# A change to a kernel

A Trainium2 kernel in raw Bass. Each change is traced through the code before it is run; then its result is given, and at the end why.

## The inputs

From the reference program:

~~~python
kernel_name = 'mk_gnn_resnorm_d2_gnn_r16_25a2c8'
~~~

The reference program's inputs, by name, type and shape:

~~~text
x: float32 [3125, 256]
src: int32 [103125]
dst: int32 [103125]
L0_gnn_Wq: float32 [256, 256]
L0_gnn_bq: float32 [256]
L0_gnn_Wk: float32 [256, 256]
L0_gnn_bk: float32 [256]
L0_gnn_Wv: float32 [256, 256]
L0_gnn_bv: float32 [256]
L0_gnn_Wp: float32 [256, 256]
L0_gnn_bp: float32 [256]
L0_gnn_ln_g: float32 [256]
L0_gnn_ln_b: float32 [256]
L0_gnn_W1: float32 [1024, 256]
L0_gnn_b1: float32 [1024]
L0_gnn_W2: float32 [256, 1024]
L0_gnn_b2: float32 [256]
L1_gnn_W_s: float32 [256, 256]
L1_gnn_W_t: float32 [256, 256]
L1_gnn_W_attn: float32 [1, 256]
L1_gnn_W_fc: float32 [256, 256]
L1_gnn_b_fc: float32 [256]
~~~

## The kernel

This version passes the check below. Parts that the changes do not touch are left out, as marked.

~~~python
from contextlib import ExitStack
import numpy as np
import concourse.bass as bass
from concourse import mybir
ALU = mybir.AluOpType
ACT = mybir.ActivationFunctionType
AX = mybir.AxisListType.X
F32 = mybir.dt.float32
BF16 = mybir.dt.bfloat16
I32 = mybir.dt.int32
I16 = mybir.dt.int16
P = 128
N_NODES = 3125
C = 256
H = 8
HD = C // H
FF = 4 * C
KC = C // P
NF = FF // P
E_DRAWN = 50000
N_EDGES = 2 * E_DRAWN + N_NODES
W = -(-N_NODES // P)
NP = W * P
FAKE = NP - 1
T = -(-N_EDGES // P)
TB = -(-T // P)
TPAD = TB * P
WN = N_NODES // W
G = 30
S = 10
THIRDS = G // S
PAIRS = G // 2
SLOTS = S // 2
FLIGHT = 5
AHEAD = 9
RING = 3
R = 2 * RING
HALVES = G // R
BLOCKS = -(-T // G)
PARTS = 3
PIECE = G // PARTS
SPAN = 2 * R
LOOKED = THIRDS * SPAN
# ... lines 44 to 54 stand in the diff
FAR_NODE = 100000.0
SPREAD = 60.0
assert W % NB == 0 and TPAD >= T + 2 * G and G == THIRDS * S and WN * W == N_NODES and VISITS > W * BLOCKS + 2
def build(nc, io):
    ctx = ExitStack()
    with ctx:
        def sb(name, shape, dt=F32):
            return ctx.enter_context(nc.sbuf_tensor("sb_" + name, shape, dt))
        def psum(name, shape, dt=F32):
            return ctx.enter_context(nc.psum_tensor("ps_" + name, shape, dt))
        def sem(name):
            return ctx.enter_context(nc.semaphore(name))
        def dram(name, shape, dt=F32):
# ... lines 68 to 79 stand in the diff
        iota_w = sb("iota_w", [P, P])
# ... lines 81 to 83 left out
        n_tab = sb("n_tab", [P, VISITS])
# ... lines 85 to 89 left out
        wqkv = sb("wqkv", [P, KC, 3 * C])
        wp = sb("wp", [P, KC, C])
        w1 = sb("w1", [P, KC, FF])
        w2 = sb("w2", [P, NF, C])
# ... lines 94 to 99 left out
        bfc = sb("bfc", [P, C])
# ... lines 101 to 108 stand in the diff
        src_hib = sb("src_hib", [P, TPAD], BF16)
        src_lob = sb("src_lob", [P, TPAD], BF16)
        e_all = sb("e_all", [P, TPAD])
        ring = sb("ring", [P, W, C])
# ... lines 113 to 120 stand in the diff
        dst_rows = early[:, 0:TPAD].bitcast(I32).rearrange("p (b e) -> p b e", b=TB)
# ... lines 122 to 129 left out
        past = early[0:W, visit_at:visit_at + VISITS]
# ... lines 131 to 136 left out
        wf = sb("wf", [1, 5, W])
# ... lines 138 to 144 stand in the diff
        drow = bits[:, 0:HALVES].bitcast(I16)
        away = bits[:, HALVES]
        lo_t = bits[:, 0:THIRDS]
        hi_g = bits[:, THIRDS:5].rearrange("p b j e -> p (b j e)")[:, 0:THIRDS * R * 3 * W].rearrange("p (c n) -> p c n", c=THIRDS)
        dst_g = sb("dst_g", [P, G])
        ex_g = sb("ex_g", [P, LOOKED])
        onehot = sb("onehot", [P, R, P])
# ... lines 152 to 161 stand in the diff
        xw, xm = xwm[:, 0], xwm[:, 1]
        xwm_flat = xwm[:].rearrange("p b s c -> p (b s c)")
        xs = msg[:].rearrange("p j c -> p (j c)")[:, 0:NB * C].rearrange("p (s c) -> p s c", s=NB)
        h0 = xm
        hn = sb("hn", [P, NB, C])
# ... lines 167 to 182 left out
        x1_rows = tr[:, 1].rearrange("p k n -> p (k n)")
        lo_row = msg[:].rearrange("p j c -> p (j c)")[:, 0:THIRDS * R * P // 2].bitcast(BF16).rearrange("p (c n) -> p c n", c=THIRDS)
        def slots_in(region, n):
            return region[:, 0:R * n].rearrange("p (j c) -> p j c", j=R)
# ... lines 187 to 195 stand in the diff
        hots_t = [xwm_flat[:, 0:G * P // 2].bitcast(BF16).rearrange("p (j n) -> p j n", j=G),
                  parts_f[:, kv_at:kv_at + G * P // 2].bitcast(BF16).rearrange("p (j n) -> p j n", j=G)]
# ... lines 198 to 204 stand in the diff
        denom = sb("denom", [P, 3, W])
# ... lines 206 to 210 left out
        px = psum("px", [P, 6, 512])
# ... lines 212 to 220 left out
        tables = sem("tables")
# ... lines 222 to 225 left out
        node_in = [sem(f"node_in{L}") for L in range(2)]
# ... lines 227 to 229 left out
        x1_row_in = sem("x1_row_in")
# ... lines 231 to 239 left out
        split_v = sem("split_v")
# ... lines 241 to 244 left out
        pool_seen = sem("pool_seen")
        slots_free = [sem(f"slots_free{L}") for L in range(3)]
# ... lines 247 to 252 left out
        expd = [sem(f"expd{L}") for L in range(2)]
# ... lines 254 to 264 left out
        na = sem("na")
        nt = sem("nt")
        npl = sem("npl")
# ... lines 268 to 273 stand in the diff
        t_ready = sem("t_ready")
        zs = sem("zs")
# ... lines 276 to 284 left out
        dpe = sem("dpe")
        fv = sem("fv")
        dsplit = sem("dsplit")
        sp_seen, act_seen = sem("sp_seen"), sem("act_seen")
        dve_seen = sem("dve_seen")
# ... lines 290 to 292 left out
        x_out = [sem(f"x_out{c}") for c in range(THIRDS)]
        x_in = [sem(f"x_in{c}") for c in range(THIRDS)]
        x1_back = [sem(f"x1_back{i}") for i in range(NB)]
# ... lines 296 to 328 left out
        FIELDS = {"tile": (0, T - 1), "node": (1, N_NODES - WN), "parity": (2, 1)}
# ... lines 330 to 342 left out
        def last_visit(eng):
            return eng.value_load(vtot[0:1, 1:2], min_val=W - 1, max_val=VISITS - 2)
        def visit_before(eng):
            return eng.value_load(vtot[0:1, 2:3], min_val=W - 2, max_val=VISITS - 3)
        def flight(p):
            return 2 * (p % RING), 2 * (p % RING) + 1
        def places(p):
            return slice(2 * (p % RING), 2 * (p % RING) + 2)
        def landed(eng, L, total, v, p):
            eng.wait_ge(gathered[p], (v + total) * 32 + 32 if L else v * 32 + 32)
        def pair(p):
            return slice(2 * (p % FLIGHT), 2 * (p % FLIGHT) + 2)
# ... lines 355 to 362 left out
        def proj_slots(p):
            return (proj_kept if streamed(p) else proj_narrow)[chunk(p)][:, in_half(p), :]
# ... lines 365 to 367 left out
        GATHERED = [[p for p in range(PAIRS) if not streamed(p) and chunk(p) == c] for c in range(THIRDS)]
        EARLY = (PAIRS + 1) // 2
        def flat(ap):
            return ap.rearrange("p o c -> p (o c)")
        def steps(names):
            return {n: i + 1 for i, n in enumerate(names)}
        def batch_steps(names):
            out, n = {}, 0
            for name in names:
                if name.endswith("*"):
                    for i in range(NB):
                        n += 1
                        out[name[:-1], i] = n
                else:
                    n += 1
# ... lines 383 to 389 stand in the diff
        DGS = steps(["shift", "dst", "gathered", "streamed"])
# ... lines 391 to 395 left out
        GTS = steps(["aggT", "y"])
# ... lines 397 to 403 stand in the diff
        late = px[:, 5, 0:C]
        tbank = [pa, pn]
        spare = parts[:].rearrange("p w a c -> p (w a c)").bitcast(F32)
# ... lines 407 to 413 stand in the diff
        block_ends = spare[0:NBLK, small_at:small_at + 2]
        block_diag = spare[0:NBLK, small_at + 2:small_at + 2 + 2 * NBLK].rearrange("p (a k) -> p a k", a=2)
# ... lines 416 to 426 left out
        hi_ex = spare_b[:, hi_at + 2 * G * W:hi_at + 5 * G * W].rearrange("p (a n j) -> p a n j", a=3, j=G)
        ex_parts = spare_b[:, hi_at + 5 * G * W:hi_at + 5 * G * W + 3 * G].rearrange("p (a j) -> p a j", a=3)
# ... lines 429 to 440 stand in the diff
                sp.dma_start(dst_ap, src_ap).then_inc(s_graph, 16)
# ... lines 442 to 453 left out
            for c in range(THIRDS):
                sp.sem_inc(x_out[c], 1)
# ... lines 456 to 462 stand in the diff
                def rows(tile, h):
# ... lines 464 to 471 stand in the diff
                        sp.sem_inc(sp_seen, 1)
                def features_out(v, tile, c):
                    fetched(v, STREAMED[c])
# ... lines 475 to 481 stand in the diff
                    sp.sem_inc(sp_seen, 1)
                    sp.wait_ge(y_stored, v * 16 + 1)
                    sp.sem_inc(sp_seen, 1)
                    sp.dma_start(y_rows[bass.ds(node, P), :], y_stage).then_inc(y_stored, 16)
                fetch, value = visit_registers(sp, f"sp{L}", "tile", "node", "parity")
                fetch(0)
                tile, node, parity = value()
# ... lines 489 to 554 left out
            sp.wait_ge(y_stored, total * 16 + 1)
            sp.sem_inc(sp_seen, 1)
            load_sums(0)
            def store_rows(it):
# ... lines 559 to 567 stand in the diff
                sp.sem_inc(sp_seen, 1)
                sp.dma_start(part_rows[bass.ds(it * (NB * P), NB * P), :, :].rearrange("(s p) a c -> p s (a c)", p=P),
                             parts[:, 0:NB].rearrange("p s a c -> p s (a c)")).then_inc(part_out, 16)
# ... lines 571 to 577 stand in the diff
                sp.wait_ge(nv, it * NV + NVS["h", NB - 1] + 1)
                sp.sem_inc(sp_seen, 1)
                load_sums(it + 1)
                sp.wait_ge(nv, it * NV + NVS["xs", NB - 1] + 1)
                sp.sem_inc(sp_seen, 1)
# ... lines 583 to 593 left out
            for c in range(THIRDS):
                sp.wait_ge(x_out[c], total * 16 + 1)
                sp.sem_inc(sp_seen, 1)
            sp.wait_ge(slots_free[1], total * PAIRS + PAIRS)
# ... lines 598 to 604 stand in the diff
            def low_rows(tile):
                sp.dma_start(lo_row, lo_rows[bass.ds(tile, LOOKED), :].rearrange("(c j) e -> c (j e)", c=THIRDS)[:, 0:R * P].partition_broadcast(P)).then_inc(lo_in, 16)
            def indices(tile, c):
                at, n = 2 * GATHERED[c][0], 2 * len(GATHERED[c])
# ... lines 609 to 615 stand in the diff
                sp.sem_inc(sp_seen, 1)
                sp.wait_ge(out_stored, v * 16 + 1)
                sp.sem_inc(sp_seen, 1)
                sp.dma_start(io["out"][bass.ds(node, WN), :], out_stage[0:WN, :]).then_inc(out_stored, 16)
            fetch, value = visit_registers(sp, "sp2", "tile")
            fetch(0)
            tile, = value()
            for c in (0, 1):
                indices(tile, c)
            low_rows(tile)
            features(0)
            sp.wait_ge(fv, FVS["den0"])
            for c in range(THIRDS):
# ... lines 629 to 637 left out
            def visit(v, earlier=None):
                fetch(v + 1)
                after, = value()
# ... lines 641 to 674 left out
        def _(pool):
# ... lines 676 to 680 left out
            total = visit_count(pool)
            def gather_pair(L, p, out, rows, done):
                for i in (0, 1):
                    pool.indirect_dma_start(
                        out=out[:, i, :], out_offset=None, in_=rows,
                        in_offset=bass.IndirectOffsetOnAxis(ap=idx[:, 2 * p + i:2 * p + i + 1], axis=0)).then_inc(done, 16)
# ... lines 687 to 692 stand in the diff
                        if p % SLOTS == 0:
# ... lines 694 to 696 left out
            def gathers_proj():
                with pool.Fori(0, total) as v:
# ... lines 699 to 704 stand in the diff
                        gather_pair(1, p, proj_slots(p), proj_rows if streamed(p) else narrow_rows, gathered[p])
# ... lines 706 to 748 left out
        def _(pe):
# ... lines 750 to 761 left out
            with pe.Fori(0, W // NB) as it:
                for s in range(NB):
# ... lines 764 to 768 left out
                    for k in range(KC):
                        mm = pe.matmul(px[:, b + 1, 0:C], xt[:, s, k, :], wqkv[:, k, 2 * C:3 * C], start=(k == 0), stop=(k == KC - 1))
                    mm.then_inc(xt_used, 1)
            pe.wait_ge(s_small, 16 * len(SMALL))
# ... lines 773 to 779 stand in the diff
                    pe.wait_ge(hot_t[L], v * HALVES + p // RING + 2)
# ... lines 781 to 791 stand in the diff
                pe.wait_ge(hot[0], v * PAIRS + p + 4)
                pe.wait_ge(slots_free[0], v * PAIRS + p + 1 + PAIRS)
# ... lines 794 to 797 left out
                into = pa if p < EARLY else px[:, FLIGHT]
                for i, j in enumerate(flight(p)):
                    mm = pe.matmul(into[:, 0:C + H], onehot[:, j, :], sums_in[:, 2 * (p % FLIGHT) + i, :], start=(p % EARLY == 0 and i == 0), stop=True,
# ... lines 801 to 811 left out
            def sums_projected(v):
                pe.wait_ge(wp_act, v * 2 + 2)
                for c in range(KC):
                    mm = pe.matmul(pn[:, C:2 * C], tr[:, 0, c, :], wp[:, c, :], start=(c == 0), stop=(c == KC - 1))
                mm.then_inc(wp_pe, 1)
            fetch, value = visit_registers(pe, "pe0", "parity")
            def visits(v, earlier=None, last=False):
                parity, = value()
                for p in range(PAIRS):
                    if not last and p + AHEAD == PAIRS:
                        fetch(v + 1)
# ... lines 823 to 831 stand in the diff
                        sums_transposed(earlier)
                    if earlier is not None and p == 11:
                        sums_projected(earlier)
            pe.wait_ge(q_ready, 1)
# ... lines 836 to 842 stand in the diff
            visits(last_visit(pe), visit_before(pe), last=True)
            sums_transposed(last_visit(pe))
            sums_projected(last_visit(pe))
            def transposed(bank, rows_s):
                for c in range(KC):
                    mm = pe.transpose(bank[:, c * P:(c + 1) * P], rows_s[:, c * P:(c + 1) * P], ident[:])
                mm.then_inc(nt, 1)
            with pe.Fori(0, W // NB) as it:
# ... lines 851 to 886 left out
                for s in range(NB):
                    after_act("x1T", s)
                    if s >= 4:
                        pe.wait_ge(ndot, it * NB + (s - 4) + 2)
                    for c in range(KC):
                        mm = pe.matmul(px[:, s % 4, :], tr[:, s, c, :], wst[:, c, :], start=(c == 0), stop=(c == KC - 1))
                    mm.then_inc(nt, 1)
# ... lines 894 to 927 stand in the diff
                    pe.wait_ge(gathered_x[p], v * 32 + 32)
                elif p == STREAMED[chunk(p)][0]:
                    pe.wait_ge(x_in[chunk(p)], v * 16 + 16)
                into = pa[:, 0:C] if p < EARLY else late
                for i in (0, 1):
                    mm = pe.matmul(into, weights[:, 2 * p + i, :], x_slots(p)[:, i, :], start=(i == 0 and p % EARLY == 0), stop=True,
# ... lines 934 to 977 left out
        def _(act):
# ... lines 979 to 1001 left out
            def node_distances(L, v, h):
                act.wait_ge(drow_in[L][h], v * 16 + 16)
                act.wait_ge(expd[L], v * PAIRS + (h + 1) * RING)
                act.sem_inc(act_seen, 1)
                act.activation(hots_t[L][:, half(h), :], drow[:, h], ACT.Abs, bias=nn_tab[:, bass.ds(v, 1)]).then_inc(far[L], 1)
            def node_onehots(L, v, h):
                act.wait_ge(far[L], v * HALVES + h + 2)
                act.activation(hots_t[L][:, half(h), :], hots_t[L][:, half(h), :], ACT.Relu, bias=1.0, scale=-1.0).then_inc(hot_t[L], 1)
# ... lines 1010 to 1078 left out
            def after_pe(it, name, s=None):
                act.wait_ge(nt, it * NT + NTS[name if s is None else (name, s)])
# ... lines 1081 to 1085 left out
            def batch(it, last=False):
# ... lines 1087 to 1091 left out
                for s in range(NB):
# ... lines 1093 to 1095 left out
                    for f in range(NF):
                        ins = act.activation(hid[:, s % 2, f, :], px[:, 2 * (s % 2) + f // 4, (f % 4) * P:(f % 4 + 1) * P], ACT.Gelu, bias=b1[:, f:f + 1])
                    ins.then_inc(na, 1)
                after_dve(it, "mv1", NB - 1)
                act.activation(rstd[:, 0, :], mv[:, :, 1], ACT.Sqrt, bias=eps[:, 0:1]).then_inc(na, 1)
                for s in range(NB):
                    after_pe(it, "x1T", s)
# ... lines 1103 to 1131 stand in the diff
            with act.Fori(0, total) as v:
                act.wait_ge(gt, v * GT + GTS["aggT"])
                act.copy(tr[:, 0], pn[:, 0:C].rearrange("p (k n) -> p k n", k=KC)).then_inc(ga, 1)
# ... lines 1135 to 1137 left out
        def _(dve):
            dve.sem_inc(qkv_out, 1)
            dve.memset(eps[:], EPS).then_inc(tables, 1)
# ... lines 1141 to 1147 stand in the diff
            dve.tensor_reduce(tile_lo[:], dst_rows, AX, ALU.min).then_inc(tables, 1)
            dve.tensor_reduce(tile_hi[:], dst_rows, AX, ALU.max).then_inc(tables, 1)
            dve.wait_ge(tables, 4)
# ... lines 1151 to 1161 left out
            dve.tensor_copy(src_f[:], src_i[:]).then_inc(tables, 1)
            dve.wait_ge(tables, 10)
            dve.tensor_scalar(dst_i[:], src_i[:], 7, None, ALU.arith_shift_right).then_inc(tables, 1)
            dve.wait_ge(tables, 12)
# ... lines 1166 to 1178 stand in the diff
                ins.then_inc(tables, 1)
                dve.wait_ge(tables, n)
# ... lines 1181 to 1242 left out
            def split(rows, width, base, stored):
                dve.wait_ge(part_out, stored * 16 + 1)
                dve.sem_inc(dve_seen, 1)
                for a in range(3):
                    dve.tensor_copy(parts[:, 0:NB, a, 0:width], rows).then_inc(split_v, 1)
                    dve.wait_ge(split_v, base + (2 * a + 1))
                    if a < 2:
                        dve.tensor_tensor(rows, rows, parts[:, 0:NB, a, 0:width], ALU.subtract).then_inc(split_v, 1)
                        dve.wait_ge(split_v, base + (2 * a + 2))
# ... lines 1252 to 1268 left out
            total = visit_count(dve)
            dve.sem_inc(summed, FLIGHT)
            dve.sem_inc(opened, 1)
            dve.sem_inc(mul1, FLIGHT)
            dve.sem_inc(slots_free[0], PAIRS)
            dve.sem_inc(slots_free[1], PAIRS)
# ... lines 1275 to 1281 stand in the diff
                dve.wait_ge(expd[0], v * PAIRS + p + 1 + PAIRS)
                landed(dve, 0, total, v, p)
# ... lines 1284 to 1343 left out
            for step in FINISH:
                finish(last_visit(dve), step)
# ... lines 1346 to 1352 stand in the diff
                for s in range(NB):
                    if n:
                        dve.wait_ge(nv, at(it, "xs", s))
                    dve.bn_stats(stats[:, s], rows[s]).then_inc(nv, 1)
# ... lines 1357 to 1372 left out
            def batch(it, last=False):
# ... lines 1374 to 1378 left out
                dve.wait_ge(x1_in, it * 16 + 1)
                for s in range(NB):
                    dve.tensor_scalar(hn[:, s], xs[:, s], mv[:, s, 0:1], rstd[:, 1, s:s + 1], ALU.subtract, ALU.mult).then_inc(nv, 1)
# ... lines 1382 to 1396 stand in the diff
            batch(W // NB - 1, last=True)
            dve.wait_ge(na, (W // NB) * NA)
# ... lines 1399 to 1403 left out
            def weighed(v, step):
                def done(name):
                    dve.wait_ge(dsplit, v * len(DS) + DS[name])
                if step == "high":
                    t0 = visit_value(dve, "tile", v)
# ... lines 1409 to 1416 left out
                if step in ("left1", "left2"):
                    a = int(step[-1])
                    done(f"part{a - 1}")
# ... lines 1420 to 1468 stand in the diff
                some = e_all[:, bass.ds(t0, G)]
                dve.tensor_tensor(some, some, dots[:, 2], ALU.add).then_inc(zs, 1)
                dve.wait_ge(zs, at("added"))
                dve.sem_inc(dve_seen, 1)
# ... lines 1473 to 1483 left out
            dve.tensor_reduce(rng[:, 0:1], e_all[:, 0:T], AX, ALU.max).then_inc(ev, 1)
# ... lines 1485 to 1491 stand in the diff
            dve.tensor_tensor(dots[:, 1, 0:1], rng_all[:, 0:1], rng_all[:, 1:2], ALU.add).then_inc(ev, 1)
            dve.wait_ge(ev, 3)
            dve.tensor_scalar(slow_i[:], dots[0:1, 1, 0:1], SPREAD, None, ALU.is_gt).then_inc(ev, 1)
# ... lines 1495 to 1499 left out
            count, pen, masked, m_edge = dots[:, 2, 0:1], stage[:, 0:2].rearrange("p j c -> p (j c)")[:, 0:T], \
# ... lines 1501 to 1591 left out
                def at(name):
                    return v * GV + GVS[name]
# ... lines 1594 to 1707 left out
~~~

## The check

Each version is built for the chip and then run in the instruction-level simulator with its race detector on. The run must end, and the outputs must be finite and agree with the reference within bounds. A version can fail by a data race, a semaphore race, a deadlock, NaN or inf, wrong values, a read of memory that it has not written, or a refusal by the build. The simulator fills memory that was never written with NaN and refuses most reads of bytes that still belong to an earlier tile.

## Change 1, to the kernel above

~~~diff
--- before.py
+++ after.py
@@ -44,11 +44,12 @@
 STREAM = (R, R, R)
 VISITS = 678
 LOW = 512
-CW = C + 2
-ROW = CW + C
+ROW = 2 * C
 NB = 5
 EPS = 1e-5
 SLOPE = 0.2
+EVEN = (1.0 + SLOPE) / 2.0
+ODD = (1.0 - SLOPE) / 2.0
 CLIP = 10.0 * float(HD) ** 0.5
 SCORE_SCALE = 1.0 / float(HD) ** 0.5
 FAR = 3.0e38
@@ -68,12 +69,12 @@
             return nc.dram_tensor(name, shape, dt, kind="Internal").ap()
         kv_rows = dram("kv_rows", [NP, 2 * C])
         proj_rows = dram("proj_rows", [NP, ROW])
-        narrow_rows = dram("narrow_rows", [NP, CW])
+        narrow_rows = dram("narrow_rows", [NP, C])
         lo_rows = dram("lo_rows", [TPAD, P], BF16)
         x_edges = dram("x_edges", [P, TPAD * C])
         feat_rows = dram("feat_rows", [NP, C])
         dst_short = dram("dst_short", [TPAD, P], I16)
-        part_rows = dram("part_rows", [NP, 3, CW], BF16)
+        part_rows = dram("part_rows", [NP, 3, C], BF16)
         y_rows = dram("y_rows", [NP, C])
         iota = sb("iota", [P, P])
         iota_b = sb("iota_b", [P, P], BF16)
@@ -101,8 +102,7 @@
         lng = sb("lng", [P, KC])
         lnb = sb("lnb", [P, KC])
         attn = sb("attn", [P, C])
-        attn_lo = sb("attn_lo", [P, C])
-        attn_hi = sb("attn_hi", [P, C])
+        attn_sign = sb("attn_sign", [P, C])
         eps = sb("eps", [P, 1])
         ndst_f = sb("ndst_f", [P, TPAD])
         src_f = sb("src_f", [P, TPAD])
@@ -113,8 +113,8 @@
         wide = sb("wide", [P, 2 * NB, C + H])
         x1 = ring[:]
         y_batch = wide[:, 0:NB, 0:C]
-        target = wide[:, NB:2 * NB, 0:CW]
-        parts = sb("parts", [P, W, 3, CW], BF16)
+        target = wide[:, NB:2 * NB, 0:C]
+        parts = sb("parts", [P, W, 3, C], BF16)
         visit_parts = parts[:, NB:NB + 2]
         ring_flat = ring[:].rearrange("p w c -> p (w c)")
         early = ring_flat
@@ -138,7 +138,7 @@
         cols = sb("cols", [W, 2])
         vtab = sb("vtab", [1, 3 * VISITS], I32)
         vtot = sb("vtot", [1, 3], I32)
-        slots = sb("slots", [P, 2 * R * CW])
+        slots = sb("slots", [P, 2 * R * C])
         stage = slots[:, 0:6 * 2 * C].rearrange("p (j c) -> p j c", j=6)
         idx = sb("idx", [P, G], I32)
         bits = sb("bits", [P, HALVES + 1, R, P], BF16)
@@ -152,10 +152,11 @@
         prod = sb("prod", [P, 3, 2 * C])
         score = sb("score", [P, FLIGHT, 2, H])
         msg = sb("msg", [P, R, C + H])
-        zbuf = wide[:, :, 0:CW]
+        zbuf = wide[:, :, 0:C]
         sums_in = wide
+        unread = onehot[:].rearrange("p j e -> p (j e)").bitcast(BF16).rearrange("p (j c) -> p j c", j=R)
         dots = sb("dots", [P, 3, G])
-        low_dots = sb("low_dots", [P, 2, G])
+        lines = sb("lines", [P, G])
         den = sb("den", [P, 3, H])
         agg = sb("agg", [P, C + H])
         xwm = sb("xwm", [P, 2, NB, C])
@@ -187,9 +188,9 @@
         def of(weights):
             return weights[:].rearrange("p k n -> p (k n)")
         proj_kept = [slots_in(ring_flat[:, 0:R * ROW], ROW), slots_in(ring_flat[:, R * ROW:2 * R * ROW], ROW), slots_in(slots, ROW)]
-        proj_narrow = [slots_in(of(w1), CW), slots_in(of(w2), CW), slots_in(xwm_flat, CW)]
+        proj_narrow = [slots_in(of(w1), C), slots_in(of(w2), C), slots_in(xwm_flat, C)]
         parts_f = parts[:].rearrange("p w a c -> p (w a c)").bitcast(F32)
-        kv_at = (NB + 2) * 3 * CW // 2 + 11
+        kv_at = (NB + 2) * 3 * C // 2 + 11
         kv_rooms = [ring_flat[:, 0:6 * 4 * C], slots[:, 0:3 * 4 * C], parts_f[:, kv_at:kv_at + 6 * 4 * C]]
         kv_pairs = [room[:, i * 4 * C:(i + 1) * 4 * C].rearrange("p (j c) -> p j c", j=2) for room, n in zip(kv_rooms, (6, 3, 6)) for i in range(n)]
         assert len(kv_pairs) == PAIRS
@@ -198,7 +199,7 @@
         x_streamed = [slots_in(slots, C), slots_in(slots[:, R * C:2 * R * C], C), slots_in(of(w1), C)]
         x_gathered = [slots_in(of(w2), C), slots_in(xwm_flat, C), slots_in(of(wqkv), C)]
         hid = stage[:, 0:4, :].rearrange("p (b f) n -> p b (f n)", b=2).rearrange("p b (f n) -> p b f n", n=P)
-        row = wqkv[:].rearrange("p k n -> p (k n)")[:, 0:NB * CW].rearrange("p (s c) -> p s c", s=NB)
+        row = wqkv[:].rearrange("p k n -> p (k n)")[:, 0:NB * C].rearrange("p (s c) -> p s c", s=NB)
         stats = sb("stats", [P, NB, 6])
         mv = sb("mv", [P, NB, 2])
         rstd = sb("rstd", [P, 2, NB])
@@ -268,6 +269,8 @@
         x1_in = sem("x1_in")
         na0 = sem("na0")
         ndot = sem("ndot")
+        lined = sem("lined")
+        attended = sem("attended")
         wp_pe = sem("wp_pe")
         wp_act = sem("wp_act")
         proj_stored = sem("proj_stored")
@@ -383,7 +386,7 @@
                     out[name] = n
             return out, n
         NVS, NV = batch_steps(["st0*", "mv0*", "rs0", "h*", "xs*", "st1*", "mv1*", "rs1", "x1*"])
-        NAS, NA = batch_steps(["hT*", "hid*", "sqrt1", "x1T*", "rows*"])
+        NAS, NA = batch_steps(["hT*", "hid*", "sqrt1", "x1T*"])
         NTS, NT = batch_steps(["hT*", "hid0", "hid1", "mlp0", "hid2", "mlp1", "hid3", "mlp2", "hid4", "mlp3", "mlp4", "x1T*", "proj*"])
         NPS, NPL = batch_steps(["xy", "xm", "xr", "xrb"])
         NDS = steps(["acc", "shift", "den0", "den1", "den2", "agg"])
@@ -397,7 +400,7 @@
         GT = len(GTS)
         FVS = steps(["iota", "dsum", "den0", "den1", "den2", "recip0", "rest0", "recip1", "rest1", "recip2", "lane", "hi", *(f"feat{i}" for i in range(NB))])
         SPLITS = 5
-        ZS = steps(["dots", "low", "masked", "kept", "added"])
+        ZS = steps(["dst", "above", "inside", "both", "masked", "kept", "added"])
         DS = steps(["ex", "part0", "left1", "part1", "left2", "part2"])
         feats = ring
         weights = parts[:].rearrange("p w a c -> p (w a c)").bitcast(F32)[:, 0:G * P].rearrange("p (j n) -> p j n", j=G)
@@ -407,7 +410,7 @@
         node_max = spare[:, 0:NP]
         node_max_all = spare[:, NP:2 * NP]
         spare_b = parts[:].rearrange("p w a c -> p (w a c)")
-        free_at, NBLK = (NB + 2) * 3 * CW // 2 + P, BLOCKS * PARTS
+        free_at, NBLK = (NB + 2) * 3 * C // 2 + P, BLOCKS * PARTS
         ones = spare[:, free_at - P:free_at]
         block_rows = spare[0:NBLK, free_at:free_at + PIECE * P].bitcast(I32)
         small_at = free_at + PIECE * P
@@ -429,12 +432,12 @@
         ex_at = -(-(hi_at + 5 * G * W + 3 * G) // 32) * 16
         ex_v, kept, left0, left1, left2 = [spare[:, ex_at + i * G:ex_at + (i + 1) * G] for i in range(5)]
         lefts = [left0, left1, left2]
-        assert ex_at + 5 * G <= W * 3 * CW // 2
+        assert ex_at + 5 * G <= W * 3 * C // 2
         GRAPH = [(src_i[:], io["src"]), (dst_i[:], io["dst"]), (dst_rows, io["dst_r"].rearrange("(b p) e -> p b e", p=P)),
                  (src_rows, io["src_r"].rearrange("(b p) e -> p b e", p=P)),
                  (block_rows, io["dst_r"][0:BLOCKS * G, :].rearrange("(k t) e -> k (t e)", t=PIECE))]
         GRAPH_ALL = 16 * len(GRAPH)
-        TABLES = {"blocks": 24, "linked": 54, "past": 56, "read": 57}
+        TABLES = {"blocks": 23, "linked": 53, "past": 55, "read": 56}
         @block.sync
         def _(sp):
             for dst_ap, src_ap in GRAPH:
@@ -456,7 +459,6 @@
             sp.wait_ge(vtab_done, 1)
             total = visit_count(sp)
             def edge_pass(L):
-                width = CW if L else C
                 all_parts = (L + 1) * (W // NB) * 16 + 1
                 def indices(tile, c):
                     sp.dma_start(idx[:, c * S:(c + 1) * S], io["src"][:, bass.ds(tile + c * S, S)]).then_inc(idx_in[L][c], 16)
@@ -464,8 +466,8 @@
                     sp.dma_start(drow[:, h].rearrange("p j e -> p (j e)"),
                                  dst_short[bass.ds(tile + h * R, R), :].rearrange("j e -> (j e)").partition_broadcast(P)).then_inc(drow_in[L][h], 16)
                 def node_parts(node, parity):
-                    sp.dma_start(visit_parts[:, bass.ds(parity, 1), :, 0:width].rearrange("p o a c -> p (o a) c"),
-                                 part_rows[bass.ds(node, P), :, 0:width]).then_inc(node_in[L], 16)
+                    sp.dma_start(visit_parts[:, bass.ds(parity, 1)].rearrange("p o a c -> p (o a c)"),
+                                 part_rows[bass.ds(node, P)].rearrange("n a c -> n (a c)")).then_inc(node_in[L], 16)
                 def fetched(v, pairs):
                     for p in pairs:
                         landed(sp, L, total, v, p)
@@ -475,7 +477,7 @@
                     sp.wait_ge(x_out[c - 1], v * 16 + (17 if c else 1))
                     sp.sem_inc(sp_seen, 1)
                     sp.dma_start(x_edges[:, bass.ds((tile + c * SPAN) * C, STREAM[c] * C)].rearrange("p (j c) -> p j c", j=STREAM[c]),
-                                 proj_kept[c][:, 0:STREAM[c], CW:ROW]).then_inc(x_out[c], 16)
+                                 proj_kept[c][:, 0:STREAM[c], C:ROW]).then_inc(x_out[c], 16)
                 def products_out(v):
                     node = visit_value(sp, "node", v)
                     sp.wait_ge(wp_act, v * 2 + 3)
@@ -559,9 +561,7 @@
                 for s in range(NB):
                     sp.wait_ge(ndot, it * NB + s + 2)
                     sp.sem_inc(sp_seen, 1)
-                    sp.wait_ge(na, it * NA + NAS["rows", s])
-                    sp.sem_inc(sp_seen, 1)
-                    sp.dma_start(proj_rows[bass.ds(it * (NB * P) + s * P, P), 0:CW], row[:, s]).then_inc(proj_stored, 16)
+                    sp.dma_start(proj_rows[bass.ds(it * (NB * P) + s * P, P), 0:C], row[:, s]).then_inc(proj_stored, 16)
                     sp.dma_start(narrow_rows[bass.ds(it * (NB * P) + s * P, P), :], row[:, s]).then_inc(proj_stored, 16)
             def store_parts(it):
                 sp.wait_ge(split_v, (W // NB + it) * SPLITS + SPLITS + 1)
@@ -571,7 +571,7 @@
             def keep(it):
                 sp.wait_ge(nv, it * NV + NVS["x1", NB - 1] + 1)
                 sp.sem_inc(sp_seen, 1)
-                sp.dma_start(proj_rows[bass.ds(it * (NB * P), NB * P), CW:ROW].rearrange("(s p) c -> p s c", p=P), hn[:]).then_inc(x1_in, 16)
+                sp.dma_start(proj_rows[bass.ds(it * (NB * P), NB * P), C:ROW].rearrange("(s p) c -> p s c", p=P), hn[:]).then_inc(x1_in, 16)
             with sp.Fori(0, W // NB - 1) as it:
                 sp.wait_ge(npl, it * NPL + NPS["xr"] + 1)
                 sp.sem_inc(sp_seen, 1)
@@ -598,7 +598,7 @@
             sp.sem_inc(sp_seen, 1)
             for i in range(NB):
                 some = slice(i * W // NB, (i + 1) * W // NB)
-                sp.dma_start(x1[:, some], proj_rows[i * W // NB * P:(i + 1) * W // NB * P, CW:ROW].rearrange("(w p) c -> p w c", p=P)).then_inc(x1_back[i], 16)
+                sp.dma_start(x1[:, some], proj_rows[i * W // NB * P:(i + 1) * W // NB * P, C:ROW].rearrange("(w p) c -> p w c", p=P)).then_inc(x1_back[i], 16)
             def stream(tile, c):
                 sp.dma_start(x_streamed[c][:, 0:STREAM[c], :],
                              x_edges[:, bass.ds((tile + c * SPAN) * C, STREAM[c] * C)].rearrange("p (j c) -> p j c", j=STREAM[c])).then_inc(x_in[c], 16)
@@ -609,7 +609,7 @@
                 sp.dma_start(idx[:, at:at + n], io["src"][:, bass.ds(tile + at, n)]).then_inc(idx_in[2][c], 16)
             def features(v):
                 node = visit_value(sp, "node", v)
-                sp.dma_start(x1_rows, proj_rows[bass.ds(node, P), CW:ROW]).then_inc(x1_row_in, 16)
+                sp.dma_start(x1_rows, proj_rows[bass.ds(node, P), C:ROW]).then_inc(x1_row_in, 16)
             def output_out(v):
                 node = visit_value(sp, "node", v)
                 sp.wait_ge(gv, v * GV + GV)
@@ -687,6 +687,9 @@
             def slot_free(L, v, p):
                 pool.wait_ge(slots_free[L], v * PAIRS + p + 1)
                 pool.sem_inc(pool_seen, 1)
+            def expanded(L, v, p):
+                pool.wait_ge(expd[L], v * PAIRS + p + PAIRS)
+                pool.sem_inc(pool_seen, 1)
             def gathers_kv():
                 with pool.Fori(0, total) as v:
                     for p in range(PAIRS):
@@ -699,6 +702,7 @@
                     for p in range(PAIRS):
                         if p % SLOTS == 0:
                             pool.wait_ge(idx_in[1][p // SLOTS], v * 16 + 16)
+                            expanded(1, v, p)
                         if p == STREAMED[chunk(p)][0]:
                             pool.wait_ge(x_out[chunk(p)], v * 16 + 1)
                         slot_free(1, v, p)
@@ -773,7 +777,7 @@
             pe.wait_ge(s_const, CONST_ALL)
             pe.wait_ge(vtab_done, 1)
             total = visit_count(pe)
-            def expand(L, width, parity, v, p):
+            def expand(L, parity, v, p):
                 if p == 0:
                     pe.wait_ge(node_in[L], v * 16 + 16)
                 if p % RING == 0:
@@ -781,11 +785,11 @@
                 if L == 0:
                     pe.wait_ge(mul1, v * PAIRS + p + 1)
                 else:
-                    pe.wait_ge(slots_free[1], v * PAIRS + p + 1 + PAIRS - RING)
+                    pe.wait_ge(slots_free[1], v * PAIRS + p + 1 + PAIRS - FLIGHT)
                 for i in (0, 1):
-                    into = px[:, p % FLIGHT, i * C:i * C + width] if L == 0 else px[:, 2 * (p % RING) + i, 0:width]
+                    into = px[:, p % FLIGHT, i * C:(i + 1) * C]
                     for a in range(3):
-                        mm = pe.matmul(into, hots_t[L][:, 2 * p + i, :], flat(visit_parts[:, bass.ds(parity, 1), a, 0:width]),
+                        mm = pe.matmul(into, hots_t[L][:, 2 * p + i, :], flat(visit_parts[:, bass.ds(parity, 1), a, :]),
                                        start=(a == 0), stop=(a == 2))
                 mm.then_inc(expd[L], 1)
             def sum_pair(v, p, earlier):
@@ -823,9 +827,9 @@
                         after, = value()
                     sum_pair(v, p, earlier)
                     if p + AHEAD < PAIRS:
-                        expand(0, C, parity, v, p + AHEAD)
+                        expand(0, parity, v, p + AHEAD)
                     elif not last:
-                        expand(0, C, after, v + 1, p + AHEAD - PAIRS)
+                        expand(0, after, v + 1, p + AHEAD - PAIRS)
                     if earlier is not None and p == 4:
                         sums_carried(earlier)
                     if earlier is not None and p == 6:
@@ -836,7 +840,7 @@
             fetch(0)
             parity, = value()
             for p in range(AHEAD):
-                expand(0, C, parity, 0, p)
+                expand(0, parity, 0, p)
             visits(0)
             with pe.Fori(0, total - 2) as u:
                 visits(pe.snap(u + 1), u)
@@ -894,34 +898,36 @@
             def denominators(v, g):
                 if g == 0:
                     pe.wait_ge(dv, v + 1)
-                for j in range(g * R, (g + 1) * R):
+                for j in range(g * THIRDS, (g + 1) * THIRDS):
                     mm = pe.matmul(pn[:, 0:3 * W], lo_hot[:, :, j], hi_ex[:, :, :, j].rearrange("p a n -> p (a n)"),
                                    start=False, stop=True, skip_group_check=True)
-                mm.then_inc(dpe, 1)
+                if g == S - 1:
+                    mm.then_inc(dpe, 1)
             def top_transposed():
                 pe.wait_ge(shift_set, 1)
                 pe.transpose(pa[0:1, 0:P], top[:, 0:1], ident[:]).then_inc(shift_pe, 1)
             def top_spread():
                 pe.wait_ge(shift_set, 2)
                 pe.matmul(pa[:, P:P + 1], ones_row[:], top[0:1, 1:2], start=True, stop=True).then_inc(shift_pe, 1)
-            def scored(v, earlier=None, second=False):
+            def scored(v, before=None, second=False):
                 parity = visit_value(pe, "parity", v)
                 for p in range(PAIRS):
-                    expand(1, CW, parity, v, p)
-                    if second and p == 2:
+                    expand(1, parity, v, p)
+                    if second and p == 7:
                         top_transposed()
-                    if second and p == 4:
+                    if second and p == 9:
                         top_spread()
-                    if earlier is not None and p >= PAIRS - HALVES:
-                        denominators(earlier, p - (PAIRS - HALVES))
+                    if before is not None and 1 <= p <= S:
+                        denominators(before, p - 1)
             pe.wait_ge(t_ready, 1)
             pe.matmul(pn[:, 0:3 * W], zeros[:, 0:P], zeros[:, P:P + 3 * W], start=True, stop=True, skip_group_check=True)
             scored(0)
-            scored(1, 0, second=True)
+            scored(1, second=True)
             with pe.Fori(0, total - 2) as u:
-                scored(pe.snap(u + 2), pe.snap(u + 1))
-            for g in range(HALVES):
-                denominators(last_visit(pe), g)
+                scored(pe.snap(u + 2), u)
+            for v in (visit_before(pe), last_visit(pe)):
+                for g in range(S):
+                    denominators(v, g)
             def sum_rows(v, p):
                 pe.wait_ge(hot[1], v * PAIRS + p + 1)
                 if not streamed(p):
@@ -1103,29 +1109,43 @@
                     act.copy(tr[:, s], tbank[s % 2][:, 0:C].rearrange("p (k n) -> p k n", k=KC)).then_inc(na, 1)
                 if not last:
                     first_roots(it + 1)
-                for s in range(NB):
-                    after_pe(it, "proj", s)
-                    act.wait_ge(proj_stored, it * (32 * NB) + 1)
-                    act.copy(row[:, s, 0:C], px[:, s % 4, 0:C])
-                    act.copy(target[:, s, 0:C], px[:, s % 4, C:2 * C]).then_inc(na, 1)
             first_roots(0)
             with act.Fori(0, W // NB - 1) as it:
                 batch(it)
             batch(W // NB - 1, last=True)
-            def node_half(v):
-                for h in range(HALVES):
-                    node_distances(1, v, h)
-                    if h:
-                        node_onehots(1, v, h - 1)
-                node_onehots(1, v, HALVES - 1)
+            def lined_up(v, p):
+                act.wait_ge(slots_free[1], v * PAIRS + p + 1 + PAIRS)
+                act.sem_inc(act_seen, 1)
+                act.wait_ge(attended, v * PAIRS + p + 1)
+                for i in (0, 1):
+                    act.activation(unread[:, 2 * (p % RING) + i], zbuf[:, 2 * (p % FLIGHT) + i, :], ACT.Identity, accum_out=lines[:, 2 * p + i:2 * p + i + 1])
+                act.activation(msg[:, places(p), 0:C], zbuf[:, pair(p), :], ACT.Abs).then_inc(lined, 1)
             def score_exps(v):
                 act.wait_ge(zs, v * len(ZS) + ZS["masked"])
                 act.wait_ge(shift_set, 3)
                 act.activation(ex_v, dots[:, 2], ACT.Exp, bias=shift[:, 0:1]).then_inc(den_ex, 1)
-            node_half(0)
-            with act.Fori(0, total - 1) as u:
-                node_half(act.snap(u + 1))
-                score_exps(u)
+            def scored(v, after=None, earlier=None):
+                for p in range(PAIRS):
+                    if p == 0 and earlier is not None:
+                        act.wait_ge(zs, earlier * len(ZS) + ZS["both"])
+                        act.sem_inc(act_seen, 1)
+                    lined_up(v, p)
+                    if earlier is not None and p == 3:
+                        score_exps(earlier)
+                    if after is not None and p % RING == 1 and p > 1:
+                        node_distances(1, after, p // RING - 1)
+                    if after is not None and p % RING == 2 and p > 2:
+                        node_onehots(1, after, p // RING - 1)
+                if after is not None:
+                    node_distances(1, after, HALVES - 1)
+                    node_onehots(1, after, HALVES - 1)
+            for h in range(HALVES):
+                node_distances(1, 0, h)
+                node_onehots(1, 0, h)
+            scored(0, 1)
+            with act.Fori(0, total - 2) as u:
+                scored(act.snap(u + 1), act.snap(u + 2), u)
+            scored(last_visit(act), earlier=visit_before(act))
             score_exps(last_visit(act))
             act.wait_ge(ev, 5)
             act.activation(e_all[:], e_all[:], ACT.Exp, bias=shift[:, 0:1]).then_inc(ea, 1)
@@ -1141,7 +1161,6 @@
             dve.memset(zeros[:], 0.0).then_inc(tables, 1)
             dve.memset(ones, 1.0)
             dve.memset(ones_row[:], 1.0)
-            dve.memset(parts[:, 0:NB, :, C:CW], 0.0)
             dve.memset(agg[:], 0.0)
             dve.wait_ge(s_graph, GRAPH_ALL)
             dve.wait_ge(s_small, 16 * len(SMALL))
@@ -1166,13 +1185,13 @@
             dve.tensor_copy(src_hi[:], dst_i[:]).then_inc(tables, 1)
             dve.wait_ge(tables, 13)
             dve.scalar_tensor_tensor(out=src_lob[:], in0=src_hi[:], scalar=float(-P), in1=src_f[:], op0=ALU.mult, op1=ALU.add).then_inc(tables, 1)
-            dve.tensor_scalar(attn_lo[:], attn[:], SLOPE, None, ALU.mult).then_inc(tables, 1)
-            dve.tensor_scalar(attn_hi[:], attn[:], 1.0 - SLOPE, None, ALU.mult).then_inc(tables, 1)
+            dve.tensor_scalar(attn_sign[:], attn[:], 0.0, 2.0 * ODD, ALU.is_gt, ALU.mult).then_inc(tables, 1)
             dve.memset(e_all[:], 0.0).then_inc(tables, 1)
-            dve.memset(target[:, :, C + 1:C + 2], 1.0).then_inc(tables, 1)
+            dve.wait_ge(tables, 15)
+            dve.tensor_scalar(attn_sign[:], attn_sign[:], -ODD, None, ALU.add).then_inc(tables, 1)
             dve.tensor_copy(src_hib[:], src_hi[:]).then_inc(tables, 1)
             dve.tensor_copy(iota_b[:], iota[:]).then_inc(tables, 1)
-            n = 20
+            n = 19
             def link(ins):
                 nonlocal n
                 n += 1
@@ -1275,7 +1294,8 @@
             dve.sem_inc(expd[0], PAIRS)
             dve.sem_inc(wp_act, 1)
             dve.sem_inc(expd[1], PAIRS)
-            dve.sem_inc(dpe, HALVES)
+            dve.sem_inc(dpe, 1)
+            dve.sem_inc(attended, RING)
             dve.sem_inc(proj_stored, 1)
             dve.sem_inc(y_stored, 1)
             def products(v, p):
@@ -1346,7 +1366,7 @@
             dve.sem_inc(nv, 1)
             dve.sem_inc(ndot, 1)
             dve.sem_inc(x1_in, 1)
-            dve.memset(row[:, :, C + 1:C + 2], 0.0).then_inc(split_v, 1)
+            dve.sem_inc(split_v, 1)
             def at(it, name, s=None):
                 return it * NV + NVS[name if s is None else (name, s)] + 1
             def statistics(it, rows, n):
@@ -1382,15 +1402,14 @@
                 if not last:
                     dve.wait_ge(nv, at(it, "x1", NB - 1))
                     first_norm(it + 1)
-                dve.memset(target[:, :, C + 1:C + 2], 1.0)
+                dve.wait_ge(proj_stored, it * (32 * NB) + 1)
+                dve.sem_inc(dve_seen, 1)
                 for s in range(NB):
-                    dve.wait_ge(na, it * NA + NAS["rows", s])
-                    dve.scalar_tensor_tensor(out=prod[:, 0, 0:C], in0=px[:, s % 4, 0:C], scalar=1.0, in1=attn_lo[:], op0=ALU.mult, op1=ALU.mult,
-                                             accum_out=row[:, s, C:C + 1])
-                    dve.scalar_tensor_tensor(out=prod[:, 1, 0:C], in0=px[:, s % 4, C:2 * C], scalar=1.0, in1=attn_lo[:], op0=ALU.mult, op1=ALU.mult,
-                                             accum_out=target[:, s, C:C + 1]).then_inc(ndot, 1)
-                    dve.wait_ge(ndot, it * NB + s + 2)
-                split(target, CW, (W // NB + it) * SPLITS + 1, W // NB + it)
+                    dve.wait_ge(nt, it * NT + NTS["proj", s])
+                    dve.tensor_tensor(row[:, s], px[:, s % 4, 0:C], attn[:], ALU.mult)
+                    dve.tensor_tensor(target[:, s], px[:, s % 4, C:2 * C], attn[:], ALU.mult).then_inc(ndot, 1)
+                dve.wait_ge(ndot, it * NB + NB + 1)
+                split(target, C, (W // NB + it) * SPLITS + 1, W // NB + it)
             first_norm(0)
             with dve.Fori(0, W // NB - 1) as it:
                 batch(it)
@@ -1420,49 +1439,61 @@
                     dve.tensor_tensor(lefts[a], lefts[a - 1], ex_parts[:, a - 1], ALU.subtract).then_inc(dsplit, 1)
                 if step == "low":
                     t0 = visit_value(dve, "tile", v)
-                    dve.wait_ge(dpe, v * HALVES + HALVES)
+                    dve.wait_ge(dpe, v + 1)
                     dve.tensor_tensor(lo_hot, low_iota, src_lob[:, bass.ds(t0, G)].unsqueeze(1).broadcast_to([P, P, G]), ALU.is_equal)
                 if step == "spread":
                     done("part2")
                     dve.wait_ge(dh, v + 1)
                     dve.tensor_tensor(hi_ex, hi_hot.unsqueeze(1).broadcast_to([P, 3, W, G]),
                                       ex_parts.unsqueeze(2).broadcast_to([P, 3, W, G]), ALU.mult).then_inc(dv, 1)
-            WEIGHED = {1: ["low"], 3: ["ex"], 4: ["part0"], 5: ["left1"], 6: ["part1", "high"], 7: ["left2", "part2", "spread"]}
+            WEIGHED = {6: ["ex"], 7: ["part0"], 8: ["left1", "low"], 9: ["part1", "high"], 10: ["left2"], 11: ["part2", "spread"]}
             def scored(v, earlier=None, second=False):
                 t0 = visit_value(dve, "tile", v)
                 def rows(p):
                     dve.wait_ge(expd[1], v * PAIRS + p + 1 + PAIRS)
                     landed(dve, 1, total, v, p)
-                    dve.tensor_tensor(zbuf[:, pair(p), :], px[:, places(p), 0:CW], proj_slots(p)[:, :, 0:CW], ALU.add).then_inc(slots_free[1], 1)
+                    dve.tensor_tensor(zbuf[:, pair(p), :], px[:, p % FLIGHT, :].rearrange("p (j c) -> p j c", j=2),
+                                      proj_slots(p)[:, :, 0:C], ALU.add).then_inc(slots_free[1], 1)
                 def attend(p):
-                    dve.wait_ge(slots_free[1], v * PAIRS + p + 1 + PAIRS)
-                    dve.tensor_copy(low_dots[:, :, 2 * p:2 * p + 2].rearrange("p c j -> p j c"), zbuf[:, pair(p), C:CW])
+                    dve.wait_ge(lined, v * PAIRS + p + 1)
                     for i in (0, 1):
-                        ins = dve.scalar_tensor_tensor(out=prod[:, p % 3, i * C:i * C + C], in0=zbuf[:, 2 * (p % FLIGHT) + i, 0:C], scalar=0.0, in1=attn_hi[:],
-                                                       op0=ALU.max, op1=ALU.mult, accum_out=dots[:, 0, 2 * p + i:2 * p + i + 1])
-                    if p == PAIRS - 1:
-                        ins.then_inc(zs, 1)
+                        ins = dve.scalar_tensor_tensor(out=prod[:, p % 3, i * C:i * C + C], in0=msg[:, 2 * (p % RING) + i, 0:C], scalar=1.0, in1=attn_sign[:],
+                                                       op0=ALU.mult, op1=ALU.mult, accum_out=dots[:, 0, 2 * p + i:2 * p + i + 1])
+                    ins.then_inc(attended, 1)
+                def at(name):
+                    return v * len(ZS) + ZS[name]
+                def inside(step):
+                    if step == "dst":
+                        dve.tensor_scalar(dst_g[:], ndst_f[:, bass.ds(t0, G)], -1.0, n_tab[:, bass.ds(v, 1)], ALU.mult, ALU.subtract).then_inc(zs, 1)
+                    if step == "above":
+                        dve.wait_ge(zs, at("dst"))
+                        dve.tensor_scalar(dots[:, 1], dst_g[:], 0.0, None, ALU.is_ge).then_inc(zs, 1)
+                    if step == "inside":
+                        dve.wait_ge(zs, at("above"))
+                        dve.scalar_tensor_tensor(out=dots[:, 1], in0=dst_g[:], scalar=float(WN - 1), in1=dots[:, 1],
+                                                 op0=ALU.is_le, op1=ALU.mult).then_inc(zs, 1)
                 rows(0)
+                rows(1)
                 for p in range(PAIRS):
-                    if p + 1 < PAIRS:
-                        rows(p + 1)
+                    if p + 2 < PAIRS:
+                        rows(p + 2)
                     attend(p)
-                    if second and p == 0:
+                    if p < 3:
+                        inside(("dst", "above", "inside")[p])
+                    if second and p == 3:
                         dve.wait_ge(shift_pe, 1)
                         dve.tensor_reduce(top[0:1, 1:2], pa[0:1, 0:P], AX, ALU.max).then_inc(shift_set, 1)
-                    if second and p == 2:
+                    if second and p == 5:
                         dve.wait_ge(shift_pe, 2)
                         dve.tensor_scalar(shift[:], pa[:, P:P + 1], -1.0, None, ALU.mult).then_inc(shift_set, 1)
                     if earlier is not None:
                         for step in WEIGHED.get(p, []):
                             weighed(earlier, step)
-                def at(name):
-                    return v * len(ZS) + ZS[name]
-                dve.wait_ge(zs, at("dots"))
-                dve.tensor_tensor(dots[:, 1], dots[:, 0], low_dots[:, 0], ALU.add).then_inc(zs, 1)
-                dve.wait_ge(zs, at("low"))
-                dve.tensor_tensor(dots[:, 2], dots[:, 1], low_dots[:, 1], ALU.mult).then_inc(zs, 1)
-                dve.tensor_copy(kept, low_dots[:, 1]).then_inc(zs, 1)
+                dve.wait_ge(attended, v * PAIRS + PAIRS + RING)
+                dve.scalar_tensor_tensor(out=dots[:, 0], in0=lines[:], scalar=EVEN, in1=dots[:, 0], op0=ALU.mult, op1=ALU.add).then_inc(zs, 1)
+                dve.wait_ge(zs, at("both"))
+                dve.tensor_tensor(dots[:, 2], dots[:, 0], dots[:, 1], ALU.mult).then_inc(zs, 1)
+                dve.tensor_copy(kept, dots[:, 1]).then_inc(zs, 1)
                 dve.wait_ge(zs, at("kept"))
                 if earlier is None:
                     dve.tensor_reduce(top[:, 0:1], dots[:, 2], AX, ALU.max).then_inc(shift_set, 1)
@@ -1485,7 +1516,7 @@
             dve.tensor_reduce(dots[:, 0, 0:1], e_all[:, 0:T], AX, ALU.min).then_inc(sv, 1)
             dve.wait_ge(sv, 2)
             dve.tensor_scalar(rng[:, 1:2], dots[:, 0, 0:1], -1.0, None, ALU.mult).then_inc(ev, 1)
-            dve.wait_ge(dpe, total * HALVES + HALVES)
+            dve.wait_ge(dpe, total + 1)
             dve.sem_inc(dve_seen, 1)
             dve.tensor_reduce(dsum[:], pn[:, 0:3 * W].rearrange("p (a w) -> p w a", a=3), AX, ALU.add).then_inc(fv, 1)
             dve.wait_ge(ep, 1)
~~~

### Trace

1. Hunks in order.
 - Constants: `ROW = 2*C`, EVEN, ODD, and CW is gone.
 - `narrow_rows` and `part_rows` narrow to C. `attn_sign` replaces two tables.
 - `target`, `parts`, `slots`, `zbuf` and `row` narrow. `unread` is a BF16 view of `onehot`, and `lines` replaces `low_dots`.
 - `kv_at`, `free_at` and the TABLES counts shift.
 - Semaphores `lined` and `attended` are added. NAS loses "rows", and ZS grows to seven steps.
 - SP stores lose a wait and a width. Pool gains `expanded`.
 - PE `expand` now uses bank `p % FLIGHT`, and the denominators run in ten pieces two visits later.
 - ACT gains `lined_up` on `zbuf`, `unread`, `msg` and `lines`, with a new visit order.
 - DVE: table counts, `dpe`/`attended` seeds, products with `attn`, `attend` reading `msg`, the inside test on `dst_g`, and the new WEIGHED places.

2. Arithmetic. Leaky(z) = 0.6z + 0.4|z|. Rows hold attn*z, so `lines` is the sum of attn*z. Multiplying |attn*z| by `attn_sign` gives 0.4*attn*|z|. The sign table is (attn>0)*0.8 - 0.4 = ±0.4. The final EVEN*lines + dots matches the old value.

3. Sizes. `slots` has 12*256 = 3072 floats, and the `stage` view, the kv room of three pairs and `proj_kept[2]` (6*512) each take 3072. The ring holds 6400 floats and two proj regions take 6144. `parts` is 9600 floats; `kv_at` = 2699, plus 6144 gives 8843. `hots_t[1]` ends at 4619. `free_at` = 2816 and `block_rows` ends at 4096. `unread` has 6*128*2 = 1536 BF16 = 6*256. The definition of `hi_at` is left out, so its assert cannot be summed; no fault is printed there.

4. Table counts. After 13: src_lob 14, attn_sign 15, e_all 16, second attn_sign 17, src_hib 18, iota_b 19. `n = 19` agrees, and the TABLES entries each fall by one. `wait_ge(tables, 15)` covers the first attn_sign write before the in-place add.

5. Is the PSUM bank reuse in `expand(1, ...)` guarded? Pair p uses bank p % 5. The wait is `slots_free[1] >= v*15+p+11`, with a seed of 15. At v=0, p=5 it asks for 16, so `rows(0)` has finished. At v=1, p=0 it asks for 26, so pairs 0 to 10 of visit 0 are read; the last user of bank 0 was pair 10. The two start groups share a bank but run one after the other, so clearing bits hurts no open sum. Closed.

6. Does the denominator pipeline deadlock? In `scored(v+1)` DVE step p=8 "low" waits `dpe >= v+1`, meaning the denominators of v-1. PE runs those in its `scored(v+1)` at p=1..10. Expanding pair 10 needs pairs 0 to 5 freed, and DVE has issued rows up to 10 by then. `dv` for v-1 was raised during visit v. It closes. The final wait `dpe >= total+1` equals seed 1 plus total.

7. Does ACT reuse `msg` and `unread` safely between pairs? `attended` starts at 3 and the wait is `v*15+p+1`. Pair 3 asks for 4, so attend(0) is done. `attend` waits `lined`. `zbuf` slots: pair p+2 is written before attend(p), five deep, and attend(p-3) closes the read of pair p-3, which shares its slot. `lines` is protected by the "both" wait at p == 0 of each later visit. Closed within the pass.

8. `inside` steps: dst 1, above 2, inside 3, both 4, masked 5, kept 6, added 7. ACT waits "masked" of the earlier visit at p == 3, which DVE raised at that visit's end. `wait_ge(zs, at("both"))` covers step 3 and the combine. Closed.

9. The Pool wait `expanded(1, v, p)` at p=5 asks `expd[1] >= v*15+20`, pairs 0 to 4 of this visit. PE needs only the previous visit's frees and `dv`, node parts and one-hots. ACT prepares the next one-hots inside the previous `scored`. No cycle appears.

10. Who else owns the bytes of `msg`, newly used in pass 1? `lo_row = msg[:]...[:, 0:THIRDS*R*P//2]` covers floats 0 to 1152 of each partition. `msg` slot j starts at j*264, so pairs 12, 13 and 14 of a visit use slots 0 to 5 (0, 528 and 1056 are the pair starts). The DMA `low_rows(tile)` therefore covers slots 0 to 3 and the head of slot 4.

11. Is that DMA ordered after the last visit's `msg` accesses? SP's printed sequence is: `x_out[c]` waits, `sp.wait_ge(slots_free[1], total * PAIRS + PAIRS)`, `sem_inc`, five x1 loads, `fetch(0)`, `indices(tile, 0)`, `indices(tile, 1)`, `low_rows(tile)`, `features(0)`, and only then `sp.wait_ge(fv, FVS["den0"])`. `slots_free[1]` reaches total*15+15 when `rows(14)` of the last visit ends.

12. Where are ACT and DVE then? In DVE's loop at p=12, `rows(14)` is issued before `attend(12)`. So attend(12), attend(13) and attend(14), all reading `msg`, lie after the increment. ACT's `lined_up(last, 14)` itself waits for that same value and then writes `msg[:, 4:6, 0:C]`. It starts at float 1056, inside the DMA's 0..1152. `x_out` concerns `proj_kept` stores and orders nothing about `msg`. The `fetch` internals are left out, but it is a register fetch. Lines 583 to 593 are left out too; they come before the `slots_free` wait, which still guards the x1 loads.

13. Before the change, pass 1 used `zbuf` and `prod` and never touched `msg`, so this early load needed no more than it had. DMA and engines run independently, and this load is ordered after ACT's and DVE's accesses of `msg` only by what SP waited for before issuing it. Nothing makes SP wait for `lined` or `attended`.

14. Remaining: `onehot` as `unread` is written only after `slots_free[1]` from the new pass, which follows PE's layer-0 reads by way of `expd`. `row` reuse waits `proj_stored` on DVE, and `ndot` guards the stores.

15. Forecast: the low-row DMA write and the last pairs' ACT writes and DVE reads of `msg` share bytes with no ordering edge. The detector should report that before any value is compared. Hidden waits in the omitted lines are the only doubt.

Verdict before the run: it fails with a data race (chance of passing: 11 in 100).

### Result

The version deadlocked.

~~~text
DeadlockException: Deadlock detected!
simulate(): machine quiescent with 43 timeline(s) still parked — deadlock:
  core 0 I-1003: parked on SemWait { wait: SyncWait { sync_type: semaphore, id: 179, ant_name: Some("far1"), wait_mode: sem_ge_reg, wait_value: None, wait_reg: Some("SP_tmp_1000") }, receive_overhead_ns: 0 }
  core 0 I-1858: parked on SemWait { wait: SyncWait { sync_type: semaphore, id: 187, ant_name: Some("expd1"), wait_mode: sem_ge_reg, wait_value: None, wait_reg: Some("Pool_tmp_1855") }, receive_overhead_ns: 8 }
  core 0 I-3647: parked on SemWait { wait: SyncWait { sync_type: semaphore, id: 166, ant_name: Some("slots_free1"), wait_mode: sem_ge_imm, wait_value: Some(38), wait_reg: None }, receive_overhead_ns: 29 }
~~~

## Trying a fix

`slots_free1` >= 38 is PE's `expand` at v=1, p=12 (15+12+1+15-5); the shown SP `far1` and Pool `expd1` waits are downstream. In `scored(1, 2, 0)` ACT calls `score_exps(0)` at p == 3, which needs `shift_set` 3. DVE raises that only after attend(5). Its attend(4) waits for `lined` 20, which ACT's pair 4 would raise. DVE has then issued rows(6), leaving `slots_free[1]` at 15+15+7 = 37. The change's `p == 3` placement closed this cycle. ACT must finish pair 5 before the exponentials, and DVE's "ex" at p=6 still gets them in time, so p == 5 fits. Separately, steps 11 and 12 hold: `low_rows` overwrites `msg` before the last attends. SP therefore waits for `attended` = total*15+3, which covers ACT through `lined`.

~~~diff
--- before.py
+++ after.py
@@ -623,4 +623,6 @@
             for c in (0, 1):
                 indices(tile, c)
+            sp.wait_ge(attended, total * PAIRS + RING)
+            sp.sem_inc(sp_seen, 1)
             low_rows(tile)
             features(0)
@@ -1131,5 +1133,5 @@
                         act.sem_inc(act_seen, 1)
                     lined_up(v, p)
-                    if earlier is not None and p == 3:
+                    if earlier is not None and p == 5:
                         score_exps(earlier)
                     if after is not None and p % RING == 1 and p > 1:
~~~

With pair 5 lined up first, DVE reaches its p == 5 step; PE's `top_spread` at pair 9 needs frees only through pair 4 and `shift_set` 2 from DVE's p == 3 step, so `shift_set` reaches 3. The "ex" step comes after attend(6), which ACT supplies after the exponentials. The `attended` target is seed 3 plus 15 per visit and does not depend on SP's later work. The remaining risk is a hidden race or layout fault in passes this run never reached. Chance of passing: 69 in 100.

The patched version passed the check.

The run confirms that both hunks together clear the deadlock and leave no reported race; neither was run alone, and the patched version was not run on a chip. The patch cures the cycle by order, keeps the whole change, and gives up issuing `low_rows` alongside the last attends. The printed messages do not show ACT's or DVE's wait, and DVE's calls of `scored` are left out; the cycle is read from the printed lines, and the PE wait for 38 against a count of 37 agrees with it. Calling the SP and Pool waits "downstream" is likely only. "overwrites `msg` before the last attends" is too firm: the order was open.

## Why change 1 failed

The deciding rule is the code's semaphore order: an engine runs its stream in order, so it cannot wait for a step that itself needs a signal from later in that stream. In the old code `attend` waited for nothing from ACT, and that protected these lines. A chip would hang too: the Trainium skill's page on debugging hangs lists unsatisfiable waits as a cause (not run). For `msg` the rule is that a DMA is ordered after another engine's accesses only through what its issuer waited for; before the change this pass left `msg` alone.

The trace in hindsight. Step 8 went wrong. It took `score_exps` as waiting only for "masked" and closed, leaving out the next line, `act.wait_ge(shift_set, 3)`. Steps 6 and 9 checked cycles without the `second=True` visit.

As for the frees, step 9's line that PE needs only the previous visit's frees holds for pairs 0 to 4, the ones that the Pool wait at p=5 asks for. It does not cover the Pool wait at p=10, which asks for pairs 0 to 9: from p=5, `expand` needs `rows(p-5)` of the same visit, so DVE's progress inside the visit enters the chain.

The `msg` race of steps 10 to 13 stands by the printed lines. The failing run, stopped in visit 1, never reached it, and the patched version adds a wait against it, so no run shows it. Step 15 ranked this late race first and missed the earlier certain stop.

To carry over. When one engine's per-pair work starts to wait on another engine that also runs a once-only step, list every wait of that step and walk the special early visits by hand, pair by pair, with the semaphore counts.
